# A change to a kernel

A Trainium2 kernel in Tile. Each change is traced through the code before it is run; then its result is given, and at the end why.

## The inputs

From the reference program:

~~~python
kernel_name = 'mk_gnn_preln_d2_gnn_r8_21e7b8'
~~~

The reference program's inputs, by name, type and shape:

~~~text
x: float32 [12500, 256]
src: int32 [200000]
dst: int32 [200000]
edge_weight: float32 [200000]
edge_weight1: float32 [200000, 1]
L0_gnn_weight: float32 [256, 256]
L1_gnn_Wq: float32 [256, 256]
L1_gnn_bq: float32 [256]
L1_gnn_Wk: float32 [256, 256]
L1_gnn_bk: float32 [256]
L1_gnn_Wv: float32 [256, 256]
L1_gnn_bv: float32 [256]
L1_gnn_Wo: float32 [256, 256]
L1_gnn_bo: float32 [256]
~~~

## The kernel

This version passes the check below. Parts that the changes do not touch are left out, as marked.

~~~python
import math
from contextlib import ExitStack
import concourse.bass as bass
from concourse import mybir
from concourse.masks import make_identity
F32 = mybir.dt.float32
I32 = mybir.dt.int32
U8 = mybir.dt.uint8
I16 = mybir.dt.int16
ALU = mybir.AluOpType
AF = mybir.ActivationFunctionType
AX = mybir.AxisListType
PSUM = bass.MemoryType.PSUM
DRAM = bass.MemoryType.DRAM
N, E, D, H, DH = 12500, 200000, 256, 8, 32
P = 128
G = 512
W = G // P
NG = (E + G - 1) // G
NBLK = (NG + P - 1) // P
TAIL = E - (NG - 1) * G
NPT = 3
NS = NPT * P
NB = 8
# ... lines 25 to 27 left out
PRE0 = 4
HC = 4
BIAS = 49152
SB = 4
SMT = ((-1, 0), (1, 1), (1, 2), (2, 2), (3, 0), (3, 0), (3, 2), (3, 2), (3, 2), (4, 0))
NQ = (N + P - 1) // P
# ... lines 34 to 47 left out
HR, CT = 38, 3
NHT = 4 * HR
GS = [(P - HR) * 4 // CT, P, P]
NGS = sum(GS)
# ... lines 52 to 58 stand in the diff
SCALE = float(DH) ** -0.5
def blk(g):
    return g // P, g % P
def sblk(g):
    b = 0
    while g >= GS[b]:
        g -= GS[b]
# ... lines 66 to 70 left out
class Gnn:
    def __init__(self, tc, ins, out):
        self.tc, self.nc, self.i, self.out = tc, tc.nc, ins, out
    def consts(self, cp):
# ... lines 75 to 77 left out
        it = cp.tile([P, P], I32, name="it")
# ... lines 79 to 81 left out
        ic = cp.tile([P, 1], I32, name="ic")
# ... lines 83 to 88 left out
        nc.vector.tensor_scalar(self.trash, self.pcol, float(N), None, op0=ALU.add)
# ... lines 90 to 94 left out
        nc.vector.tensor_reduce(self.selg, self.ident[:nb, :nb].rearrange("p (g h) -> p g h", h=H), op=ALU.add, axis=AX.X)
        nc.vector.tensor_reduce(self.selh, self.ident[:nb, :nb].rearrange("p (g h) -> p h g", h=H), op=ALU.add, axis=AX.X)
# ... lines 97 to 99 left out
    def sort_consts(self, it, ic):
        nc, kp = self.nc, self.k0
        ev = kp.tile([P, 1], I32, name="ev")
        nc.vector.tensor_scalar(ev, ic, 1, None, op0=ALU.bitwise_and)
        self.sgn = kp.tile([P, 1], F32, name="sgn")
        nc.vector.tensor_scalar(self.sgn, ev, -2.0, 1.0, op0=ALU.mult, op1=ALU.add)
        gr = kp.tile([P, P], I32, name="gr")
        nc.vector.tensor_scalar(gr, it, 1, None, op0=ALU.logical_shift_right)
        nc.vector.tensor_tensor(gr, gr, it, op=ALU.bitwise_xor)
        self.turn = kp.tile([P, 7, P], F32, name="turn")
        for j in range(7):
            bt = kp.tile([P, P], I32, name="bt", bufs=2)
            nc.vector.tensor_scalar(bt, gr, j, 1, op0=ALU.logical_shift_right, op1=ALU.bitwise_and)
            nc.vector.tensor_scalar(self.turn[:, j], bt, -2.0, 1.0, op0=ALU.mult, op1=ALU.add)
        self.iop = self.tp.tile([P, G], F32, name="iop")[:, :P]
        nc.vector.tensor_copy(self.iop, self.iof)
    def load_group_rows(self, t, v, b, pad):
        nc = self.nc
        if b < NBLK - 1:
            nc.sync.dma_start(t, v[b * P * G:(b + 1) * P * G].rearrange("(p e) -> p e", e=G))
            return
        r = NG - 1 - b * P
# ... lines 122 to 125 left out
        if pad:
            nc.sync.dma_start(t[r:r + 1, TAIL:, None],
                              bass.AP(tensor=v.tensor, offset=v.offset + E - 1, ap=[[1, 1], [0, G - TAIL], [1, 1]]))
    def cols(self, rows, ng, outs):
        nc = self.nc
        pc = self.tp.tile([P, G], F32, name="tps", bufs=2).rearrange("p (w e) -> p w e", e=P)
        for w in range(W):
            nc.tensor.transpose(pc[:, w, :ng], rows[:ng, w * P:(w + 1) * P], self.ident[:ng, :ng])
        for o in outs:
            nc.scalar.copy(o[:, :ng, :].rearrange("p g w -> p w g"), pc[:, :, :ng])
    def prep_a(self, b):
        nc, cp, wp = self.nc, self.kp, self.wp
        ng = min(P, NG - b * P)
        si = wp.tile([P, G], I32, name="si", bufs=1)
        self.load_group_rows(si, self.i["src"], b, True)
        di = wp.tile([P, G], I32, name="di", bufs=1)
        self.load_group_rows(di, self.i["dst"], b, True)
        ei = wp.tile([P, G], F32, name="W")
        self.load_group_rows(ei, self.i["edge_weight"], b, False)
        if b < NPT:
            ki = wp.tile([P, G], I32, name="ki", bufs=1)
            nc.vector.tensor_scalar(ki, si, float(BIAS), None, op0=ALU.add)
            if b == 0:
                nc.vector.tensor_scalar(ki[:HR], ki[:HR], float(HBIAS - BIAS), None, op0=ALU.add)
# ... lines 150 to 155 left out
    def prep_c(self, b):
        nc, cp, wp = self.nc, self.kp, self.wp
# ... lines 158 to 165 left out
        nc.vector.tensor_scalar(gb[:, 3:4], df[:, 0:1], 1.0, None, op0=ALU.add)
        for j, c, o in ((4, PACE * (1 + 1e-5), -OL - 1), (5, PACE * (1 - 1e-5), OU)):
            v = gb[:, j:j + 1]
            nc.vector.tensor_scalar(v, self.pcol, c, c * (b * P + o), op0=ALU.mult, op1=ALU.add)
            nc.vector.tensor_scalar(v, v, 0.0, None, op0=ALU.max)
            nc.vector.tensor_scalar(v, v, v, None, op0=ALU.mult)
        nc.vector.tensor_scalar(gb[:, 0:1], df[:, 0:1], gb[:, 4:5], float(N - P), op0=ALU.max, op1=ALU.min)
        nc.vector.tensor_scalar(gb[:, 6:7], df[:, 0:1], gb[:, 4:5], gb[:, 5:6], op0=ALU.max, op1=ALU.min)
        gi = cp.tile([P, 7], I32, name=f"gi{b}")
# ... lines 175 to 185 left out
        l0 = self.l0r = self.k0.tile([P, G], F32, name="l0r")
# ... lines 187 to 191 left out
    def sort(self, b):
        nc, wp, tp = self.nc, self.wp, self.tp
# ... lines 194 to 196 left out
        def stage(d, flip=False, kp=None, vp=None, rows=False):
# ... lines 198 to 213 left out
            m = wp.tile([P, G // 2], I32, name="m").rearrange("p (n m) -> p n m", m=e)
# ... lines 215 to 225 left out
        def turned(t, apart=False):
# ... lines 227 to 230 left out
        for k in range(1, 10):
            stage(1 << (k - 1), True)
            yield
            for j in range(k - 2, -1, -1):
                stage(1 << j)
                yield
        for k in range(10, 17):
            own = b == 0 and k == 16
            kt, vt = turned(K, own), turned(V, own)
            K = wp.tile([P, G], F32, name="K")
            nc.vector.tensor_tensor(K.rearrange("p (w e) -> p w e", e=P), kt.rearrange("p (w e) -> p w e", e=P),
                                    self.turn[:, k - 10][:, None, :].to_broadcast([P, W, P]), op=ALU.mult)
            V = wp.tile([P, G], F32, name="W")
            nc.scalar.copy(V, vt)
            for j in range(k - 10, -1, -1):
                stage(1 << j, vp=vt if j == k - 10 else None, rows=True)
                yield
            if own:
                for d in (P, 2 * P):
                    stage(d, rows=True)
                    yield
            if k == 16:
                break
            kt, vt = turned(K), turned(V)
            K = wp.tile([P, G], F32, name="K")
            nc.scalar.copy(K, kt)
            V = wp.tile([P, G], F32, name="W")
            nc.scalar.copy(V, vt)
            stage(G // 2, kp=kt, vp=vt)
            yield
            for j in range(7, -1, -1):
                stage(1 << j)
                yield
        k0 = self.k0
        dT = k0.tile([P, G], I32, name=f"dT{b}")
        ki = K.bitcast(I32)
        nc.vector.tensor_scalar(dT, ki, (1 << 14) - 1, None, op0=ALU.bitwise_and)
        sp = wp.tile([P, G], I32, name="sp", bufs=1)
        nc.vector.tensor_scalar(sp, ki, 14, None, op0=ALU.logical_shift_right)
        sf = wp.tile([P, G], F32, name="spf", bufs=1)
        nc.vector.tensor_copy(sf, sp)
# ... lines 272 to 277 stand in the diff
        nc.scalar.copy(eT, V)
        yield
        rows = turned(sf)
        bc = wp.tile([P, 1], F32, name="bc", bufs=1)
        nc.vector.tensor_reduce(bc, rows, op=ALU.min, axis=AX.X)
        nc.vector.memset(bc[0:1], float(BIAS))
        gs = k0.tile([P, 1], I32, name=f"gs{b}")
        far = None
        if b == 1:
            far = k0.tile([P, 4], F32, name="far")
            nc.vector.tensor_scalar(far[:, 0:1], self.pcol, BPACE, float(BIAS - BM), op0=ALU.mult, op1=ALU.add)
            nc.vector.tensor_scalar(far[:, 1:2], far[:, 0:1], 2.0 * BM, None, op0=ALU.add)
            nc.vector.tensor_scalar(far[:, 2:3], bc, far[:, 0:1], far[:, 1:2], op0=ALU.max, op1=ALU.min)
            nc.vector.tensor_tensor(far[:, 3:4], far[:, 2:3], bc, op=ALU.not_equal)
            bc = far[:, 2:3]
        nc.vector.tensor_scalar(gs, bc, -float(BIAS), None, op0=ALU.add)
# ... lines 294 to 300 left out
        yield
# ... lines 302 to 304 left out
        fm = wp.tile([P, 4], F32, name="fm", bufs=1)
        nc.vector.tensor_reduce(fm[:, 0:1], cs, op=ALU.max, axis=AX.X)
        nc.vector.tensor_scalar(cs, cs, self.pcol, None, op0=ALU.is_equal)
        nc.vector.tensor_reduce(fm[:, 1:2], sT, op=ALU.max, axis=AX.X)
        nc.vector.tensor_scalar(fm[:, 2:3], bs[:, P - 1:], float(N - P + BIAS), None, op0=ALU.is_lt)
        nc.vector.tensor_scalar(fm[:, 3:4], fm[:, 1:2], float(P - 1), None, op0=ALU.is_gt)
        nc.vector.tensor_scalar(fm[:, 0:1], fm[:, 0:1], float(P), None, op0=ALU.is_gt)
        nc.vector.tensor_tensor(fm[:, 2:3], fm[:, 2:3], fm[:, 3:4], op=ALU.max)
        if far is not None:
            nc.vector.tensor_tensor(fm[:, 2:3], fm[:, 2:3], far[:, 3:4], op=ALU.max)
        nc.vector.tensor_tensor(self.fl[:, b, 0:1], fm[:, 0:1], fm[:, 2:3], op=ALU.max)
        self.part[b] = dT, eT, sT, gs, cs
# ... lines 317 to 320 left out
    def paced(self, B, at, n, first, pace, bias, margin):
        nc = self.nc
        lo = self.wp.tile([P, G], F32, name="pf", bufs=1)
        for j in range(0, n, P):
            m = min(P, n - j)
            nc.vector.tensor_scalar(lo[:, j:j + m], self.iof[:, :m], pace, bias - margin + pace * j, op0=ALU.mult, op1=ALU.add)
        nc.vector.tensor_tensor(B, at, lo[:, :n], op=ALU.max)
        nc.vector.tensor_scalar(lo[:, :n], lo[:, :n], 2.0 * margin, None, op0=ALU.add)
        nc.vector.tensor_tensor(B, B, lo[:, :n], op=ALU.min)
        nc.vector.tensor_tensor(lo[:, :n], B, at, op=ALU.not_equal)
        nc.vector.tensor_reduce(self.fm[:, first:first + 1], lo[:, :n], op=ALU.max, axis=AX.X)
        nc.vector.tensor_scalar(self.fm[:, first + 1:first + 2], B[:, n - 1:n], float(N - P + bias), None, op0=ALU.is_lt)
    def tile_bases(self, dT, sf, eT, turned):
        nc, k0, wp, tp = self.nc, self.k0, self.wp, self.tp
        rows = turned(sf)
        bc = wp.tile([P, W], F32, name="bc4", bufs=1)
        nc.vector.tensor_reduce(bc, rows.rearrange("p (w e) -> p w e", e=P), op=ALU.min, axis=AX.X)
        br = tp.tile([P, G], F32, name="tps", bufs=2)
        for w in range(W):
            nc.tensor.transpose(br[:, w * P:(w + 1) * P], bc[:, w:w + 1].to_broadcast([P, P]), self.ident)
        sT = k0.tile([P, G], F32, name="sT0")
        nc.scalar.copy(self.in_order(sT), self.by_col(sf))
# ... lines 343 to 348 stand in the diff
        self.paced(B, bs[:, NHT:].rearrange("p (j i) -> p j i", i=CT)[:, :, 0], n, 0, CPACE, BIAS, CM)
        gs = k0.tile([1, n], I32, name="gs0")
        nc.vector.tensor_scalar(gs, B[0:1], -float(BIAS), None, op0=ALU.add)
        st = sT[:, NHT:].rearrange("p (j i) -> p j i", i=CT)
        nc.vector.tensor_tensor(st, st, B[:, :, None].to_broadcast([P, n, CT]), op=ALU.subtract)
        cs = k0.tile([P, n], F32, name="cs0")
        self.part[0] = dT, eT, sT, gs, cs
        yield
        nc.vector.memset(cs[:, 0:1], -1.0)
        nc.vector.tensor_sub(cs[:, 1:], B[:, 1:], B[:, :n - 1])
        nc.vector.tensor_reduce(self.fm[:, 2:3], cs, op=ALU.max, axis=AX.X)
        nc.vector.tensor_scalar(cs, cs, self.pcol, None, op0=ALU.is_equal)
        self.hb = bs
    def hot_prep(self):
# ... lines 363 to 368 stand in the diff
        self.gh = k0.tile([1, n], I32, name="gh")
        nc.vector.tensor_scalar(self.gh, B[0:1], -float(HBIAS), None, op0=ALU.add)
        nc.vector.tensor_tensor(sT[:, :n], sT[:, :n], B, op=ALU.subtract)
        nc.vector.tensor_reduce(fm[:, 6:7], sT, op=ALU.max, axis=AX.X)
        mv = self.mv = self.cew.rearrange("p g w -> p (g w)")[:, :n]
        nc.vector.tensor_sub(bs[:, 1:n], B[:, 1:], B[:, :n - 1])
        nc.vector.tensor_reduce(fm[:, 5:6], bs[:, 1:n], op=ALU.max, axis=AX.X)
        nc.vector.tensor_tensor(mv[:, 1:], sT[:, :n - 1], bs[:, 1:n], op=ALU.is_equal)
        nc.vector.tensor_tensor(mv[:, 1:], mv[:, 1:], eT[:, :n - 1], op=ALU.mult)
        nd = self.nd = self.csf.rearrange("p g w -> p (g w)")[:, P + P // 2:P + P // 2 + n]
        nc.vector.tensor_scalar(self.in_order(nd), self.by_col(dT)[:, :, :, :HR], -1.0, None, op0=ALU.mult)
        nc.vector.tensor_reduce(fm[:, 7:8], nd, op=ALU.min, axis=AX.X)
        nc.vector.tensor_scalar(fm[:, 7:8], fm[:, 7:8], -1.0, None, op0=ALU.mult)
# ... lines 382 to 388 stand in the diff
        if i == 0:
            self.hx[c] = self.wp.tile([P, HC, D], F32, name="xh", bufs=3)
        v = self.hv[j] = nc.sync.value_load(self.gh[0:1, j:j + 1], min_val=max(0, int(HPACE * j - HM) - 1),
                                            max_val=min(N - 1, int(HPACE * j + HM) + 2))
        nc.sync.dma_start(self.hx[c][:, i], self.A[1][bass.ds(v, P), :])
    def hot_ones(self, j):
        nc = self.nc
        _, eT, sT, _, _ = self.part[0]
        h = self.ho[j] = self.wp.tile([P, D], F32, name="h", bufs=3)
        nc.scalar.activation(h[:, :P], self.iof, AF.Abs, bias=self.nd[:, j:j + 1])
        nc.scalar.activation(h[:, :P], h[:, :P], AF.Relu, bias=1.0, scale=-1.0)
        nc.vector.tensor_scalar(h[:, P:], self.iop, sT[:, j:j + 1], eT[:, j:j + 1], op0=ALU.is_equal, op1=ALU.mult)
    def hot_pair(self, j):
        nc = self.nc
        ps = self.hp[j] = self.tp.tile([P, G], F32, name="pt", bufs=1)
        h = self.ho[j]
        nc.tensor.matmul(ps[:, :P], h[:, :P], h[:, P:], start=True, stop=(j == 0))
        if j:
            nc.tensor.matmul(ps[:, 0:1], self.ho.pop(j - 1)[:, :P], self.mv[:, j:j + 1], start=False, stop=True)
# ... lines 408 to 414 stand in the diff
        self.nc.vector.tensor_add(x, self.hp.pop(j)[:, D:], x)
    def hot_store(self, j):
        c, i = divmod(j, HC)
        self.nc.sync.dma_start(self.AH[bass.ds(self.hv.pop(j), P), :], self.hx[c][:, i])
# ... lines 419 to 424 left out
        nc, wp = self.nc, self.wp
# ... lines 426 to 430 left out
    def ln_root(self, mv, r):
        sd = self.wp.tile([P, 2], F32, name="sd", bufs=5)
        self.nc.scalar.activation(sd[:r, 0:1], mv[:r, 1:2], AF.Sqrt, bias=self.eps[:r])
# ... lines 434 to 438 left out
    def ln_norm(self, xt, h, sd, r):
        self.nc.scalar.activation(h[:r], xt[:r], AF.Relu, bias=sd[:r, 1:2], scale=sd[:r, 0:1])
    def load_l0(self, g):
        nc, wp = self.nc, self.wp
        b, p = blk(g)
        v = nc.sync.value_load(self.gi[b][p:p + 1, 0:1], min_val=int((PACE * (g - OL - 1)) ** 2) - 2, max_val=N - P)
        hw = wp.tile([P, D], F32, name="hw")
        nc.sync.dma_start(hw, self.HW[bass.ds(v, P), :])
        sr = wp.tile([P, W, P], I16, name="sr")
        nc.sync.dma_start(sr.rearrange("p w e -> p (w e)"),
                          bass.AP(tensor=self.SR.tensor, offset=self.SR.offset + p * G, ap=[[0, P], [1, G]]))
        self.ld[g] = hw, sr
    def bank(self):
        return self.tp.tile([P, G], F32, name="pg", bufs=2)
    def group_l0(self, g):
        nc, wp = self.nc, self.wp
        p = blk(g)[1]
        hw, sr = self.ld.pop(g)
        S = wp.tile([P, W, P], F32, name="S", bufs=1)
# ... lines 458 to 461 left out
        for w in range(W):
            nc.vector.tensor_scalar(oh[:, w], self.iop, self.cl0[:, p, w:w + 1], self.cew[:, p, w:w + 1],
# ... lines 464 to 468 left out
        idx = wp.tile([P, W], I32, name="idx")
        nc.vector.tensor_tensor(idx, tr, self.csf[:, p], op=ALU.max)
        yield
        pct = self.bank().rearrange("p (w e) -> p w e", e=P)
        for w in range(W):
            nc.tensor.matmul(pct[:, w], oh[:, w], S[:, w], start=True, stop=True)
        yield
        ct = wp.tile([P, W, P], F32, name="ct", bufs=1)
        nc.scalar.copy(ct, pct)
        ms = wp.tile([P, W, D], F32, name="ms")
        for a in range(W // 2):
            pm = self.bank().rearrange("p (c d) -> p c d", d=D)
            for c in range(2):
                nc.tensor.matmul(pm[:, c], ct[:, 2 * a + c], hw, start=True, stop=True)
            yield
            nc.scalar.copy(ms[:, 2 * a:2 * a + 2], pm)
        for w in range(W):
            yield
            nc.gpsimd.indirect_dma_start(
                out=self.A[0], out_offset=bass.IndirectOffsetOnAxis(ap=idx[:, w:w + 1], axis=0),
                in_=ms[:, w], in_offset=None, compute_op=ALU.add)
    def hidden(self):
        nc, wp, tp = self.nc, self.wp, self.tp
# ... lines 492 to 499 stand in the diff
        def load(c):
            X[c] = wp.tile([P, HC, D], F32, name="xh", bufs=3)
            v, n = rows(self.i["x"], c)
            nc.sync.dma_start(X[c][:, :n], v)
            if N - (c * HC + n) * P < P and n < HC:
                nc.sync.dma_start(X[c][:N % P, n], self.i["x"][N - N % P:N])
        def tile_of(i):
            return divmod(i, HC) + (min(P, N - i * P),)
        def last(i):
            return i % HC == HC - 1 or i == nt - 1
        def stats(i):
            c, j, r = tile_of(i)
            if j == 0:
                M[c] = wp.tile([P, HC, 2], F32, name="mv4", bufs=4)
                if nt - c * HC <= HC:
                    nc.vector.memset(M[c], 1.0)
            k = chunks.index(c) + 1
            if j == 1 and k < nch:
                load(chunks[k])
            if j < HC - 1:
                nc.scalar.activation(junk[:r], X[c][:r, j], AF.Copy, scale=-1.0 / D, accum_out=M[c][:r, j, 0:1])
            else:
                st = wp.tile([P, 6], F32, name="st")
                nc.vector.bn_stats(st[:r], X[c][:r, j])
                nc.vector.bn_aggr(M[c][:r, j], st[:r])
                nc.vector.tensor_tensor(M[c][:r, j], M[c][:r, j], unit[:r], op=ALU.mult)
            T[i] = {}
        def square(i):
            c, j, r = tile_of(i)
            if j < HC - 1:
                nc.scalar.activation(junk[:r], X[c][:r, j], AF.Square, bias=M[c][:r, j, 0:1], accum_out=M[c][:r, j, 1:2])
        def root(i):
            c, j, r = tile_of(i)
            if last(i):
                R[c] = wp.tile([P, HC], F32, name="sd4", bufs=3)
                nc.scalar.activation(R[c][:, :j + 1], M[c][:, :j + 1, 1], AF.Sqrt, bias=self.eps, scale=1.0 / D)
        def scale(i):
            c, j, r = tile_of(i)
            if last(i):
                nc.vector.reciprocal(R[c][:, :j + 1], R[c][:, :j + 1])
# ... lines 540 to 549 stand in the diff
            r = tile_of(i)[2]
            ht = T[i]["ht"] = wp.tile([P, 2, P], F32, name="ht", bufs=3)
# ... lines 552 to 558 stand in the diff
            c, j, r = tile_of(i)
            if j == 0:
                Y[c] = wp.tile([P, HC, D], F32, name="yh")
            nc.scalar.activation(Y[c][:r, j], T.pop(i)["ph"][:r], AF.Copy, scale=R[c][:r, j:j + 1])
# ... lines 563 to 568 stand in the diff
        unit = self.k0.tile([P, 2], F32, name="unit")
        nc.vector.memset(unit[:, 0:1], -1.0)
# ... lines 571 to 581 stand in the diff
        return [(w * P + p, w * P + p) for w in range(W)]
    def load_s(self, g):
        nc = self.nc
# ... lines 585 to 592 stand in the diff
        oh = self.ohs[g] = self.wp.tile([P, W, P], F32, name="ohs")
        for w, (_, t) in enumerate(self.tiles(b, p)):
            c = slice(t, t + 1)
            self.nc.vector.tensor_scalar(oh[:, w], self.iop, sT[:, c], eT[:, c], op0=ALU.is_equal, op1=ALU.mult)
    def sum_s(self, g, mid=None):
        nc = self.nc
        b, p = sblk(g)
        oh, hg = self.ohs.pop(g), self.hg.pop(g)
        pg = self.pgs[g] = self.bank()[:, :D]
        n = len(self.tiles(b, p))
        for w in range(n):
            if p and w == n - 1:
                nc.tensor.matmul(pg[0:1], self.part[b][4][:, p:p + 1], self.wn[g - 1], start=False, stop=False)
            nc.tensor.matmul(pg, oh[:, w], hg[:, w], start=(w == 0), stop=(w == n - 1))
            if w == 1 and mid is not None:
                mid()
        self.wn.pop(g - 1, None)
    def window_s(self, g):
        b, p = sblk(g)
        gs = self.part[b][3]
        pace, m = ((CPACE, CM), (BPACE, BM), (0, N))[b]
        v = self.base[g] = self.nc.sync.value_load(gs[0:1, p:p + 1] if b == 0 else gs[p:p + 1, 0:1],
                                                   min_val=max(0, int(pace * p - m) - 1),
                                                   max_val=min(N - 1, int(pace * p + m) + 2))
        if b == 1:
            assert self.hs == NHT or HPACE * self.hs - HM - 3 > BPACE * p + BM + 3 + P
        tw = self.tw[g] = self.wp.tile([P, D], F32, name="tw", bufs=4)
        self.nc.sync.dma_start(tw, (self.A[0], self.AH, self.A[2])[b][bass.ds(v, P), :])
    def carry_s(self, g):
        b, p = sblk(g)
        if p < GS[b] - 1:
            wn = self.wn[g] = self.wp.tile([P, D], F32, name="wn")
            self.nc.scalar.copy(wn, self.pgs[g])
    def store_s(self, g):
        nc = self.nc
        ws = self.wp.tile([P, D], F32, name="ws", bufs=4)
        nc.vector.tensor_add(ws, self.pgs.pop(g), self.tw.pop(g))
        v = self.base.pop(g)
# ... lines 631 to 635 left out
        nc.sync.dma_start(self.A[1 + b][bass.ds(v, P), :], to)
        self.ss = g + 1
    def project_s(self, t):
        nc, wp, tp, X = self.nc, self.wp, self.tp, self.X
        def turn(X):
            X["pt"] = tp.tile([P, G], F32, name="pt", bufs=1)[:, :D].rearrange("p (k e) -> p k e", e=P)
            for k in range(2):
                nc.tensor.transpose(X["pt"][:, k], X["h"][:, k * P:(k + 1) * P], self.ident)
# ... lines 644 to 647 left out
        def stats(X):
            X["mv"] = self.ln_stats(X["x"], P)
        def root(X):
            X["sd"] = self.ln_root(X["mv"], P)
        def scale(X):
            self.ln_scale(X["sd"], X["mv"], P)
        def norm(X):
            X["h"] = wp.tile([P, D], F32, name="h", bufs=3)
            self.ln_norm(X["x"], X["h"], X["sd"], P)
        def turned(X):
# ... lines 658 to 660 left out
        def put(X):
# ... lines 662 to 668 left out
    def init_table(self, k, eng):
# ... lines 670 to 673 left out
        for j in range(ZC):
            s = slice(j * n, (j + 1) * n)
            yield lambda s=s: eng.dma_start(tv[:, s], xv[:, s])
    def zero_agg(self, z, eng):
# ... lines 678 to 681 left out
        for j in range(0, q, nz):
            n = min(nz, q - j)
            yield lambda j=j, n=n: eng.dma_start(av[:, j * w:(j + n) * w], z[:, :n * w])
        yield lambda: eng.dma_start(self.AG[P * q:], z[:m, :w])
    def prep_b(self):
        nc, cp, wp = self.nc, self.kp, self.wp
# ... lines 688 to 705 left out
        self.bias = self.wk.tile([P, 2, D], F32, name="bias", bufs=1)
# ... lines 707 to 711 left out
    def rows(self, t, c, n):
        return t[:NR0].rearrange("(p j) d -> p j d", p=P)[:, c * n:(c + 1) * n]
    def project(self):
        nc, wp, tp = self.nc, self.wp, self.tp
        for i in range(NQ):
# ... lines 717 to 724 left out
            pt = tp.tile([P, 2, P], F32, name="pt", bufs=2)
# ... lines 726 to 752 left out
        nc, wp = self.nc, self.wp
# ... lines 754 to 760 left out
        T, r = self.ot[i], min(P, N - i * P)
# ... lines 762 to 764 left out
        nc, wp = self.nc, self.wp
# ... lines 766 to 770 left out
    def out_turn(self, i):
        T, r = self.ot[i], min(P, N - i * P)
        T["at"] = self.wp.tile([P, 2, P], F32, name="at", bufs=1)
        self.normed_cols(T["an"], T["at"], r)
    def normed_cols(self, an, at, r):
        nc = self.nc
        pt = self.tp.tile([P, 2, D], F32, name="pq", bufs=3)[:, 0].rearrange("p (k e) -> p k e", k=2)
# ... lines 778 to 781 left out
        T, r = self.ot[i], min(P, N - i * P)
        T["po"] = self.mixed(T["at"], r)
    def out_add(self, i):
        T, r = self.ot[i], min(P, N - i * P)
# ... lines 786 to 812 left out
    def prep_s(self, b):
        nc, wp = self.nc, self.wp
# ... lines 815 to 819 left out
        pf = wp.tile([P, G], F32, name="pf", bufs=1)
# ... lines 821 to 834 left out
        nc.vector.tensor_scalar(t, sl, 0.0, float(QW), op0=ALU.is_equal, op1=ALU.mult)
# ... lines 836 to 843 left out
        nc.vector.tensor_tensor(t, pf, df, op=ALU.not_equal)
# ... lines 845 to 854 left out
        nc.vector.tensor_tensor(t, pf, df, op=ALU.is_gt)
        nc.vector.tensor_tensor(bad, bad, t, op=ALU.max)
        late = wp.tile([P, 2], F32, name="late")
# ... lines 858 to 865 left out
        nc.vector.tensor_scalar(t, self.l0r, 0.0, None, op0=ALU.is_lt)
        nc.vector.tensor_tensor(bad[:ng], bad[:ng], t[:ng], op=ALU.max)
        nc.vector.tensor_reduce(self.fl[:, b, 0:1], bad, op=ALU.max, axis=AX.X)
    def load_l1(self, g):
        nc, wp = self.nc, self.wp
        b, p = blk(g)
        i = g % SB
        if i == 0:
            ns = min(SB, NG - g)
# ... lines 875 to 886 left out
        for w in range(W):
            nc.gpsimd.indirect_dma_start(out=kv[:, w], out_offset=None, in_=self.KV,
                                         in_offset=bass.IndirectOffsetOnAxis(ap=self.csi[b][:, p, w:w + 1], axis=0))
# ... lines 890 to 894 left out
        nc.scalar.activation(oht, sl, AF.Abs, bias=self.npcol[:QW])
        nc.scalar.activation(oht, oht, AF.Relu, bias=1.0, scale=-1.0)
# ... lines 897 to 903 left out
        nc.scalar.activation(oh, oh, AF.Relu, bias=1.0, scale=-1.0)
        self.oh[g] = oh
    def similarity(self, g):
        nc, wp, tp = self.nc, self.wp, self.tp
# ... lines 908 to 920 left out
    def softmax_steps(self, k):
        nc, wp, tp = self.nc, self.wp, self.tp
        nb = min(NB, NG - k * NB)
        R = nb * H
        T = {}
# ... lines 926 to 954 left out
        def to_cols():
            pp = T["pp"] = tp.tile([P, W, NB, H], F32, name="pp", bufs=2)
# ... lines 957 to 973 left out
        nc, wp, tp = self.nc, self.wp, self.tp
# ... lines 975 to 1049 left out
    def merge_steps(self):
        nc, wp, tp = self.nc, self.wp, self.tp
        NR = 2 * NG
        KB = (NR + P - 1) // P
        R0 = NR - (KB - 1) * P
        pd = self.PD
        T = {}
# ... lines 1057 to 1063 left out
        def rows(k):
            return slice(R0 + (k - 1) * P, R0 + k * P) if k else slice(0, R0)
        def loads():
            pdr = self.NSL.rearrange("p b g w -> p (b g w)")[:, :KB * P]
            S = self.CI.rearrange("p b g w -> p (b g w)")[:, :KB * P].bitcast(F32).rearrange("p (k e) -> p k e", k=KB)
# ... lines 1069 to 1113 left out
        def factor_cols():
            pf = T["pf"] = tp.tile([P, G], F32, name="ps", bufs=1)[:, :KB * H].rearrange("p (k h) -> p k h", h=H)
# ... lines 1116 to 1122 left out
        def own_rows():
            T["xr"] = big(KB * D, KB)
            for k in range(KB):
                r = size(k)
                nc.gpsimd.indirect_dma_start(
                    out=T["xr"][:r, k], out_offset=None, in_=self.A[NPT],
                    in_offset=bass.IndirectOffsetOnAxis(ap=T["nid"][:r, k:k + 1], axis=0))
# ... lines 1130 to 1172 left out
    def output(self):
        nc, wp, tp = self.nc, self.wp, self.tp
        X, AN, O, AT = {}, {}, {}, {}
        def head(i):
# ... lines 1177 to 1190 left out
            pt = tp.tile([P, 2, P], F32, name="ptc", bufs=2)
            for k in range(2):
                nc.tensor.transpose(pt[:, k], AN[c][:, j, k * P:(k + 1) * P], self.ident)
            at = AT[i] = wp.tile([P, 2, P], F32, name="at")
            nc.scalar.copy(at, pt)
        def tail(i):
            c, j = divmod(i, CJ)
            at = AT.pop(i)
# ... lines 1199 to 1220 left out
    def flags(self):
        nc, wp = self.nc, self.wp
        r = wp.tile([P, 2], F32, name="flr")
        nc.vector.tensor_reduce(r, self.fl.rearrange("p b c -> p c b"), op=ALU.max, axis=AX.X)
        pt = self.tp.tile([P, G], F32, name="pt", bufs=1)[:2, :P]
        nc.tensor.transpose(pt, r, self.ident)
        m = wp.tile([2, 1], F32, name="flm")
        nc.vector.tensor_reduce(m, pt, op=ALU.max, axis=AX.X)
# ... lines 1229 to 1233 left out
        nc, wp = self.nc, self.wp
# ... lines 1235 to 1240 left out
    def gather(self, name, tab, idx, width):
        t = self.wp.tile([SW, width], F32, name=name, bufs=1)
        self.nc.gpsimd.indirect_dma_start(out=t, out_offset=None, in_=tab,
                                          in_offset=bass.IndirectOffsetOnAxis(ap=idx[:, 0:1], axis=0))
        return t
    def row_of(self, col):
        pt = self.tp.tile([SW, SW], F32, name="prow", bufs=1)
        self.nc.tensor.transpose(pt, col.to_broadcast([SW, SW]), self.ident[:SW, :SW])
        return pt
    def same(self, idx):
        nc, wp = self.nc, self.wp
        f = wp.tile([SW, 1], F32, name="sff", bufs=1)
        nc.vector.tensor_copy(f, idx)
        S = wp.tile([SW, SW], F32, name="sS", bufs=1)
# ... lines 1255 to 1259 left out
        first = wp.tile([SW, 1], I32, name="sfirst", bufs=1)
        nc.vector.tensor_tensor(first, cnt, f, op=ALU.max)
# ... lines 1262 to 1268 left out
        nc.gpsimd.indirect_dma_start(out=tab, out_offset=bass.IndirectOffsetOnAxis(ap=first[:, 0:1], axis=0),
                                     in_=t, in_offset=None, compute_op=ALU.add)
    def rest_l0(self):
        tc, nc, I = self.tc, self.nc, self.i
        with tc.tile_pool(name="ws", bufs=1) as self.wp, \
                tc.tile_pool(name="ps", bufs=1, space=PSUM) as self.tp:
            for f in self.init_table(NPT, nc.sync):
                f()
            with tc.For_i(0, E // SW, 1) as i:
# ... lines 1278 to 1280 left out
                S, first = self.same(si)
                self.add_rows(self.A[NPT], S, first, msg, D)
    def rest_l1(self):
        tc, nc, I = self.tc, self.nc, self.i
        with tc.tile_pool(name="ws", bufs=1) as self.wp, \
                tc.tile_pool(name="ps", bufs=1, space=PSUM) as self.tp:
# ... lines 1287 to 1296 left out
            with tc.For_i(0, E // SW, 1) as i:
# ... lines 1298 to 1303 left out
                nc.vector.tensor_reduce(sim, q.rearrange("p (h d) -> p h d", h=H), op=ALU.add, axis=AX.X)
                nc.sync.dma_start(self.SS[bass.ds(i * SW, SW), :], sim)
                S, first = self.same(di)
                nc.vector.tensor_scalar(S, S, 1.0, -NEG, op0=ALU.subtract, op1=ALU.mult)
                new = wp.tile([SW, H], F32, name="snew")
                for hh in range(H):
                    t = wp.tile([SW, SW], F32, name="smx")
                    nc.vector.tensor_tensor(t, self.row_of(sim[:, hh:hh + 1]), S, op=ALU.add)
                    nc.vector.tensor_reduce(new[:, hh:hh + 1], t, op=ALU.max, axis=AX.X)
                nc.vector.tensor_tensor(new, new, old, op=ALU.max)
                nc.gpsimd.indirect_dma_start(out=self.MT, out_offset=bass.IndirectOffsetOnAxis(ap=first[:, 0:1], axis=0),
                                             in_=new, in_offset=None)
            with tc.For_i(0, E // SW, 1) as i:
                si, di = self.edge_cols(i, (("s", I["src"], I32), ("d", I["dst"], I32)))
# ... lines 1318 to 1320 left out
                nc.sync.dma_start(sim, self.SS[bass.ds(i * SW, SW), :])
                nc.vector.tensor_sub(sim, sim, m)
                pv = wp.tile([SW, D + H], F32, name="spv")
                nc.scalar.activation(pv[:, D:], sim, AF.Exp, scale=SCALE)
# ... lines 1325 to 1327 left out
                S, first = self.same(di)
                self.add_rows(self.AG, S, first, pv, D + H)
    def layer0(self):
        tc, nc = self.tc, self.nc
        ET = mybir.EngineType
        with tc.tile_pool(name="k0", bufs=1) as self.k0, tc.tile_pool(name="w0", bufs=2) as self.wp, \
                tc.tile_pool(name="p0", bufs=1, space=PSUM) as self.tp:
# ... lines 1335 to 1338 left out
            self.w0 = self.k0.tile([P, 2, D], F32, name="w0")
            self.ld, self.part, self.hg, self.ohs, self.pgs, self.wn, self.tw, self.base, self.X = [{} for _ in range(9)]
            fill = list(self.init_table(0, nc.sync)) + [
                lambda t=t: nc.sync.dma_start(t[N:], self.zrow) for t in self.A + [self.AH]]
            fill2 = list(self.zero_agg(self.z[:, :D + H], nc.sync))
            todo = {}
            def at(t, *fs):
                todo.setdefault(t, []).extend(fs)
            for b in range(NBLK):
                at(154 + 20 * b, lambda b=b: self.prep_s(b))
            at(132, lambda: nc.sync.dma_start(self.Q[N:], self.zrow))
            at(133, lambda: nc.sync.dma_start(self.KV[N:], self.z[:, :2 * D]))
            at(1, self.hot_prep)
            at(240, self.prep_b)
            at(292, self.flags)
            def fills(n):
                for _ in range(n):
                    if fill:
                        fill.pop(0)()
            with tc.manual_schedule(engines={ET.SP, ET.PE, ET.DVE, ET.Activation, ET.Pool}):
                self.prep_a(0)
                self.KS = self.sort(0)
                next(self.KS)
# ... lines 1362 to 1373 stand in the diff
                    if s == 24:
                        for g in range(NS, NS + 2):
                            self.load_l0(g)
                        gs = list(range(NS, NG))
                    if s > 28:
                        if live is None and gs:
                            g = gs.pop(0)
                            live = self.group_l0(g)
                        if live is not None and next(live, self) is self:
                            live = None
                            if gs and gs[0] + 1 < NG:
                                self.load_l0(gs[0] + 1)
                    if s > 0:
                        fills(2)
# ... lines 1388 to 1401 stand in the diff
                        self.prep_a(b + 1)
                        self.prep_c(b + 1)
                        job = self.sort(b + 1)
                    if t < NGS:
                        if t + PRE0 < NGS:
                            self.load_s(t + PRE0)
# ... lines 1408 to 1411 left out
                    if job is not None and p > 3:
                        quota += 1.2 if b == 0 else 1.14
                        while quota >= 1.0:
                            quota -= 1.0
# ... lines 1416 to 1421 stand in the diff
                        self.store_s(t - 1)
                    if b == 2 and p == 0:
                        for g in range(t, t + 3):
                            self.window_s(g)
                    if hq:
                        self.hot_store(hq[0])
                        self.hs = hq.pop(0) + 1
                    while hl < min(NHT, due + 2) and t >= H0 - 2:
                        assert self.ss == GS[0] or CPACE * self.ss - CM - 3 > HPACE * hl + HM + 3 + P
                        self.hot_load(hl)
                        if hl == 0:
                            self.hot_ones(0)
                        hl += 1
                    todo_hot = due > (self.hs + len(hq))
                    mid = None
                    if todo_hot:
                        hj = self.hs
                        hq.append(hj)
                        mid = lambda: self.hot_pair(hj)
                    if t < NGS:
                        self.sum_s(t, mid)
                    if todo_hot:
# ... lines 1444 to 1454 stand in the diff
        tc, nc = self.tc, self.nc
        SP = mybir.EngineType.SP
        self.df, self.gb, self.gi, self.csi, self.nsl = {}, {}, {}, {}, {}
        with ExitStack() as es:
            cp = es.enter_context(tc.tile_pool(name="c", bufs=1))
            self.dp = es.enter_context(tc.tile_pool(name="dram", bufs=1, space=DRAM))
            self.kp = cp
            self.KV = self.dp.tile([N + P, 2 * D], F32, name="KV")
            self.Q = self.dp.tile([N + P, D], F32, name="Q")
# ... lines 1464 to 1469 stand in the diff
            self.PR = self.dp.tile([2 * NG, D + H], F32, name="PR")
            self.MT = self.dp.tile([N + P, H], F32, name="MT")
            self.SS = self.dp.tile([E, H], F32, name="SS")
            self.AG = self.dp.tile([N + P, D + H], F32, name="AG")
            self.NSL = cp.tile([P, NBLK, P, W], F32, name="nsl")
            self.CI = cp.tile([P, NBLK, P, W], I32, name="ci")
            self.ME = self.dp.tile([NBLK * 2 * P], F32, name="ME")
            self.fl = cp.tile([P, NBLK, 2], F32, name="fl")
            self.hx, self.hv, self.ho, self.hp, self.ha, self.hs, self.ss = {}, {}, {}, {}, {}, 0, 0
            self.pm = cp.tile([H, NBT * NB * 2], F32, name="pm")
            self.AH = self.dp.tile([N + P, D], F32, name="acch")
            self.A = [self.dp.tile([N + P, D], F32, name=f"acc{k}") for k in range(NPT + 1)]
            with tc.tile_pool(name="wk", bufs=1) as self.wk:
                self.layer0()
                hook(self, "l0")
                with tc.If(self.flag(0) > 0):
                    self.rest_l0()
                    with tc.tile_pool(name="wB", bufs=2) as self.wp, \
                            tc.tile_pool(name="pB", bufs=1, space=PSUM) as self.tp:
                        self.project()
            hook(self, "b")
            with tc.tile_pool(name="w1", bufs=2) as self.wp, tc.tile_pool(name="p1", bufs=1, space=PSUM) as self.tp:
# ... lines 1492 to 1495 left out
            with tc.If(self.flag(1) > 0):
                self.rest_l1()
                hook(self, "m")
                with tc.tile_pool(name="w3", bufs=3) as self.wp, tc.tile_pool(name="p3", bufs=1, space=PSUM) as self.tp:
# ... lines 1500 to 1522 left out
~~~

## The check

Each version is built for the chip and then run in the instruction-level simulator with its race detector on. The run must end, and the outputs must be finite and agree with the reference within bounds. A version can fail by a data race, a semaphore race, a deadlock, NaN or inf, wrong values, a read of memory that it has not written, or a refusal by the build. The simulator fills memory that was never written with NaN and refuses most reads of bytes that still belong to an earlier tile. Tile gives a tile its slot at its first write; tiles of one tag take their slots in the order in which the code first writes them, while other ready work may be reordered; a deadlock over slots is found when the kernel is built.

## Change 1, to the kernel above

~~~diff
--- before.py
+++ after.py
@@ -52,7 +52,9 @@
 HBIAS = BIAS - 16384
 CPACE, HPACE, BPACE = N / GS[0], N / NHT, N / P
 CM, HM, BM = 160, 240, 130
-H0, H1 = 66, 236
+H0, H1 = 81, 236
+NHA = 12
+HT0, HT1 = 5, 92
 NEG = -3.0e38
 EPS = 1e-5
 SW = 125
@@ -272,6 +274,8 @@
         eT = k0.tile([P, G], F32, name=f"eT{b}")
         if b == 0:
             nc.scalar.copy(self.in_order(eT), self.by_col(V))
+            self.dA = self.l0r.bitcast(I32)
+            nc.vector.tensor_scalar(self.dA, dT, float(NHA * P - 1), None, op0=ALU.min)
             yield
             yield from self.tile_bases(dT, sf, eT, turned)
             return
@@ -343,6 +347,7 @@
         bs = wp.tile([P, G], F32, name="sf", bufs=1)
         nc.scalar.copy(self.in_order(bs), self.by_col(br))
         self.fm = k0.tile([P, 9], F32, name="fm0")
+        nc.vector.memset(self.fm, 0.0)
         nc.vector.memset(bs[:, NHT:NHT + 1], float(BIAS))
         n = GS[0]
         B = self.cl0.rearrange("p g w -> p (g w)")[:, :n]
@@ -363,6 +368,9 @@
         nc, k0, wp = self.nc, self.k0, self.wp
         dT, eT, sT, _, _ = self.part[0]
         bs, fm, n = self.hb, self.fm, NHT
+        far = wp.tile([P, G], F32, name="pf", bufs=1)
+        nc.vector.tensor_tensor(far, dT, self.dA, op=ALU.not_equal)
+        nc.vector.tensor_reduce(fm[:, 8:9], far, op=ALU.max, axis=AX.X)
         nc.vector.memset(bs[:, 0:1], float(HBIAS))
         B = self.csf.rearrange("p g w -> p (g w)")[:, :n]
         self.paced(B, bs[:, :n], n, 3, HPACE, HBIAS, HM)
@@ -382,7 +390,7 @@
         nc.vector.tensor_scalar(fm[:, 6:8], fm[:, 6:8], float(P - 1), None, op0=ALU.is_gt)
         nc.vector.tensor_scalar(fm[:, 5:6], fm[:, 5:6], float(P), None, op0=ALU.is_gt)
         nc.vector.tensor_scalar(fm[:, 2:3], fm[:, 2:3], float(P), None, op0=ALU.is_gt)
-        nc.vector.tensor_reduce(self.fl[:, 0, 0:1], fm[:, :8], op=ALU.max, axis=AX.X)
+        nc.vector.tensor_reduce(self.fl[:, 0, 0:1], fm, op=ALU.max, axis=AX.X)
     def hot_load(self, j):
         nc = self.nc
         c, i = divmod(j, HC)
@@ -408,7 +416,7 @@
         a = self.ha[j] = self.wp.tile([P, 2, P], F32, name="ht", bufs=3)
         nc.scalar.copy(a[:, 0], ps[:, :P])
     def hot_apply(self, j):
-        self.nc.tensor.matmul(self.hp[j][:, D:], self.ha.pop(j)[:, 0], self.w0[:, 0], start=True, stop=True)
+        self.nc.tensor.matmul(self.hp[j][:, D:], self.ha.pop(j)[:, 0], self.hr, start=True, stop=True)
     def hot_add(self, j):
         c, i = divmod(j, HC)
         x = self.hx[c][:, i]
@@ -492,8 +500,12 @@
         nt = (N + P - 1) // P
         X, Y, T, M, R = {}, {}, {}, {}, {}
         nch = (nt + HC - 1) // HC
-        chunks = list(range(nch - 2, nch)) + list(range(nch - 2))
+        na = NHA // HC
+        first = list(range(nch - 2, nch)) + list(range(na))
+        chunks = first + list(range(na, nch - 2))
         seq = [i for c in chunks for i in range(c * HC, min(nt, (c + 1) * HC))]
+        ns = sum(min(nt, (c + 1) * HC) - c * HC for c in first)
+        late = set(seq[ns:])
         def rows(t, c):
             n = min(HC * P, N - c * HC * P) // P
             return t[c * HC * P:(c * HC + n) * P].rearrange("(k p) d -> p k d", p=P), n
@@ -540,10 +552,14 @@
         def norm(i):
             c, j, r = tile_of(i)
             h = T[i]["h"] = wp.tile([P, D], F32, name="h", bufs=3)
-            nc.gpsimd.tensor_scalar(h[:r], X[c][:r, j], M[c][:r, j, 0:1], None, op0=ALU.add)
+            if i in late:
+                nc.scalar.activation(h[:r], X[c][:r, j], AF.Identity, bias=M[c][:r, j, 0:1])
+            else:
+                nc.gpsimd.tensor_scalar(h[:r], X[c][:r, j], M[c][:r, j, 0:1], None, op0=ALU.add)
         def turn(i):
             r = tile_of(i)[2]
-            pt = T[i]["pt"] = tp.tile([P, G], F32, name="pt", bufs=1)[:, :D].rearrange("p (k e) -> p k e", e=P)
+            T[i]["pp"] = tp.tile([P, G], F32, name="pt", bufs=1)
+            pt = T[i]["pt"] = T[i]["pp"][:, :D].rearrange("p (k e) -> p k e", e=P)
             for k in range(2):
                 nc.tensor.transpose(pt[:, k, :r], T[i]["h"][:r, k * P:(k + 1) * P], self.ident[:r, :r])
         def turned(i):
@@ -552,7 +568,7 @@
             nc.scalar.activation(ht[:, :, :r], T[i]["pt"][:, :, :r], AF.Relu)
         def mult(i):
             r = tile_of(i)[2]
-            ph = T[i]["ph"] = self.bank()[:, :D]
+            ph = T[i]["ph"] = T[i]["pp"][:, D:] if i in late else self.bank()[:, :D]
             for k in range(2):
                 nc.tensor.matmul(ph[:r], T[i]["ht"][:, k, :r], self.w0[:, k], start=(k == 0), stop=(k == 1))
         def put(i):
@@ -563,6 +579,8 @@
             if j == HC - 1 or i == nt - 1:
                 v, n = rows(self.HW, c)
                 nc.sync.dma_start(v, Y[c][:, :n])
+                if c < na:
+                    nc.sync.dma_start(rows(self.HA, c)[0], Y[c][:, :n])
                 if r < P:
                     nc.sync.dma_start(self.HW[N - r:N], Y[c][:r, n])
         junk = tp.tile([P, G], F32, name="kp", bufs=1)[:, :D]
@@ -571,11 +589,23 @@
         nc.vector.memset(unit[:, 1:2], float(D))
         load(chunks[0])
         fs = ((turned, 6), (put, 8), (turn, 5), (mult, 7), (norm, 4), (scale, 4), (stats, 0), (square, 2), (root, 3))
-        for s in range(nt + 8):
+        for s in range(ns + 8):
             for f, k in fs:
-                if 0 <= s - k < nt:
+                if 0 <= s - k < ns:
                     f(seq[s - k])
             yield
+        self.ready = True
+        yield
+        junk = wp.tile([P, W, P], F32, name="ct", bufs=1).rearrange("p w e -> p (w e)")[:, :D]
+        ls = ((mult, 7, 0), (stats, 0, 1), (square, 2, 1), (put, 7, 1), (root, 3, 1), (scale, 4, 1), (norm, 5, 1),
+              (turn, 6, 2), (turned, 6, 2))
+        n = nt - ns
+        for s in range(n + 7):
+            for pos in range(3):
+                for f, k, at in ls:
+                    if at == pos and 0 <= s - k < n:
+                        f(seq[ns + s - k])
+                yield
     def tiles(self, b, p):
         if b == 0:
             return [(tile_col(t), t) for t in range(NHT + CT * p, NHT + CT * p + CT)]
@@ -585,8 +615,9 @@
         b, p = sblk(g)
         hg = self.hg[g] = self.wp.tile([P, W, D], F32, name="hg", bufs=PRE0 + 2)
         for w, (c, _) in enumerate(self.tiles(b, p)):
-            nc.gpsimd.indirect_dma_start(out=hg[:, w], out_offset=None, in_=self.HW,
-                                         in_offset=bass.IndirectOffsetOnAxis(ap=self.part[b][0][:, c:c + 1], axis=0))
+            ix, tab = (self.part[b][0], self.HW) if b else (self.dA, self.HA)
+            nc.gpsimd.indirect_dma_start(out=hg[:, w], out_offset=None, in_=tab,
+                                         in_offset=bass.IndirectOffsetOnAxis(ap=ix[:, c:c + 1], axis=0))
     def onehot_s(self, g):
         b, p = sblk(g)
         _, eT, sT, _, _ = self.part[b]
@@ -1362,12 +1393,13 @@
                 self.prep_c(0)
                 nc.sync.dma_start(self.w0, self.i["L0_gnn_weight"].rearrange("(k p) o -> p k o", p=P))
                 fills(2)
-                rest = [self.KS, self.hidden()]
-                s, gs, live = 0, [], None
-                while rest or live:
-                    for f in list(rest):
-                        if (f is self.KS or s * 85 % 100 < 85) and next(f, self) is self:
-                            rest.remove(f)
+                self.ready, HT = False, self.hidden()
+                s, gs, live, going = 0, [], None, True
+                while going or live or gs or not self.ready:
+                    if going:
+                        going = next(self.KS, self) is not self
+                    if not self.ready:
+                        next(HT)
                     if s == 3:
                         self.prep_a(NPT)
                         self.prep_c(NPT)
@@ -1388,14 +1420,24 @@
                     s += 1
                 for g in range(PRE0):
                     self.load_s(g)
-                nc.sync.dma_start(self.w0[:, 0], self.HW[:P])
+                self.hr = self.wp.tile([P, D], F32, name="hw")
+                nc.sync.dma_start(self.hr, self.HA[:P])
                 self.onehot_s(0)
                 for g in range(2):
                     self.window_s(g)
-                job, quota, hq, hl = None, 0.0, [], 0
+                job, quota, hq, hl, late, made = None, 0.0, [], 0, True, 0
+                def table(pos, t):
+                    nonlocal late, made
+                    goal = (3 * (NQ - NHA - 2 - HC) + 21) * (t - HT0 + 1) / (HT1 - HT0)
+                    while late and made < goal and (pos is None or made % 3 == pos):
+                        made += 1
+                        late = next(HT, self) is not self
+                        if pos is not None:
+                            break
                 for t in range(NGS + 6):
                     b, p = sblk(t) if t < NGS else (NPT, t - NGS)
                     due = min(NHT, max(0, round((t - H0) * NHT / (H1 - H0))))
+                    table(0, t)
                     if hq:
                         self.hot_add(hq[0])
                     if p == 2 and b + 1 < NPT:
@@ -1416,6 +1458,7 @@
                             if next(job, self) is self:
                                 job, quota = None, 0.0
                                 break
+                    table(1, t)
                     if t + 2 < NGS and (sblk(t + 2)[0] < 2 or b == 2 and p > 0):
                         self.window_s(t + 2)
                     if 0 < t <= NGS:
@@ -1444,11 +1487,13 @@
                         self.hot_apply(hj)
                         if hj + 1 < NHT:
                             self.hot_ones(hj + 1)
+                    table(2, t)
                     self.project_s(t)
                     for f in todo.get(t, []):
                         f()
                     if t >= 122 and t % 2 == 0 and fill2:
                         fill2.pop(0)()
+                    assert not late or t < GS[0] - PRE0 - 3
                 assert self.hs == NHT and not hq
                 assert job is None and not fill and not fill2
     def run(self, hook=lambda k, n: None):
@@ -1464,6 +1509,7 @@
             self.HT = self.dp.tile([P, 2, N + P], F32, name="HT")
             self.SR = self.dp.tile([NG - NS, G], I16, name="SR")
             self.HW = self.dp.tile([N, D], F32, name="HW")
+            self.HA = self.dp.tile([NHA * P, D], F32, name="HA")
             self.SL = self.dp.tile([NG, G], U8, name="SL")
             self.MK = self.dp.tile([NG, G + 4], F32, name="MK")
             self.PD = self.dp.tile([NBLK * 2 * P], F32, name="PD")
~~~

### Trace

1. Hunks in order.
- Constants: H0 goes from 66 to 81. NHA=12, HT0=5 and HT1=92 are new.
- sort: `self.dA` is a bitcast of `l0r`; it receives dT clamped to 1535.
- tile_bases: memset of fm (9 columns). hot_prep: `far` (tag pf) flags clamped indices in column 8. The final reduce takes all 9 columns.
- hot_apply: the rhs becomes `self.hr`.
- hidden: split into an early part (`first`) and a late part. Late tiles normalise on ScalarE, and `mult` writes the upper half of the same `pt` bank. An HA copy is added. A second loop has three yields per step. The new junk sits on tag ct.
- load_s: b=0 reads HA through dA.
- layer0: new loop condition, hr on tag hw, `table(pos, t)` called three times per t, and an assert.
- run: HA in DRAM, [1536, 256].

2. Early part of hidden. nt = 98 and nch = 25, so `first` = [23, 24, 0, 1, 2]. Tiles: 4+2+12 = 18 = ns. The loop runs 26 steps; the last put (k=8) is at s=25. `self.ready = True` comes on the next resume, followed by a yield. Does the driver loop stop early? `while going or live or gs or not self.ready` keeps going while the sort runs. The sort has 45 yields for k=1..9 alone, so s passes 24 and gs is filled. This closes.

3. HA coverage: chunks 0, 1 and 2 are each full (512 rows), so `rows(self.HA, c)[0]` covers 1536 rows. dA is at most 1535, and hr reads rows 0 to 127. All rows are written before the first load_s, in an order Tile tracks. A larger index raises flag column 8. This closes at `float(NHA * P - 1)`.

4. dA shares bytes with l0r, which prep_s compares with 0.0 at t≥154. The lines that write l0r and the middle of prep_s are left out, so whether it is rewritten there cannot be seen. The tile's reads by load_s for b=0 end at t=115, before t=154.

5. The second `junk` is a rebinding that the closures stats and square see. Tag ct is used otherwise only by group_l0, and all of those have ended (`live` and `gs` are empty). The Identity activation with a [r,1] bias pointer is an ordinary ScalarE form. For the late `mult`, `pp[:, D:]` is 256 fp32 in the same bank as pt. The ScalarE read of pt precedes the matmul through ht, and the transposes write bits over other columns. `start=True` clears bits only, as the Trainium skill's PSUM page states, so pt's data stays. This closes.

6. Pace of `table`. The goal is (3*80+21)*(t-4)/87 = 3*(t-4). At t=5 the goal is 3: table(0), table(1) and table(2) each advance once. So late step s = t-5, with position 0, 1 and 2 at the three calls. n = 80 gives 87*3 = 261 yields, the last at t=91. At t=92 one more `next` returns self and late becomes False. The assert limit is 120-4-3 = 113, so it holds. HW is read by b=1 loads only from t=116. This closes.

7. Do late tiles overlap the hot pipeline? Hot starts by `due = round((t-81)*152/155)`. At t=82 due is 1, and at t=83 it is 2. `hot_load(0)` with `hot_ones(0)` runs at t=79 (`t >= H0 - 2`). Late norm (k=5) runs for s up to 84, i.e. t=89; late turn (k=6) up to t=90. So from t=82 to 90 both run, and they share tag `pt` (bufs=1) and tag `h` (bufs=3).

8. Order inside t=82: table(0) mult; table(1) norm, writing h (call it N82); sum_s with `mid` = hot_pair(0), writing pt as hp[0]; `hot_apply(0)` into hp[0][:, D:]; `hot_ones(1)`, writing a new h; then table(2): turn and turned. In t=83: table(0), then `hot_add(hq[0])`, the last reader of hp[0].

9. Tag pt. The turn at table(2,82) makes a new `pt` with one buffer. Its transposes need hp[0] released, and the last access is `self.hp.pop(j)[:, D:]` in hot_add(0) on VectorE, written later in the code. That alone need not close a cycle: on TensorE hot_add needs only hot_apply, which stands ahead of the transposes. What stands ahead of hot_add on VectorE decides it.

10. Tag h, three slots.
- A late h is written at table(1,t) and last read by turn at table(2,t+1).
- The hot h of j=0 (H0) is written at t=79 and last read by `self.ho.pop(j - 1)` in hot_pair(1) at t=83.
- t=79: N78, N79 and H0 are held; N78 frees at table(2,79).
- t=80: N79, H0, N80; t=81: N80, H0, N81. Each frees its oldest late tile at table(2).
- t=82: after table(1), H0, N81 and N82 are held. N81's reader is the turn at table(2,82).
- `hot_ones(hj + 1)` stands before `table(2, t)`, so H1 is a fourth tile while all three slots are occupied.

11. The cycle. H1's first write is the ScalarE Abs in hot_ones(1); it waits for a slot. H0 frees only through hot_pair(1) at t=83. N82 frees through table(2,83). The earliest is N81, through the transposes at table(2,82). Those wait for pt, held by hp[0] until hot_add(0). On VectorE, hot_add(0) stands behind hot_ones(1)'s `nc.vector.tensor_scalar(h[:, P:], ...)`, which writes H1 and needs its slot. So H1 waits for N81's turn, that turn waits for hot_add(0), and hot_add(0) waits behind H1's VectorE write.

12. Could reordering break it? The code runs inside `tc.manual_schedule(engines={SP, PE, DVE, Activation, Pool})`, so VectorE and TensorE order is as written. Could hp[0] be freed earlier? hot_store and hot_add both come at t=83, so no. In the former version hidden had finished before the main loop, and project_s's own pt turn belongs to the tail, so this mix of tags is new.

13. Weighing. Steps 2 to 6 close, apart from the unseen l0r lines. Steps 9 to 11 give a closed wait at t=82 with concrete slots, independent of data, and it would be met while the kernel is being built, before any values exist. The only softness is whether the manual order is strict. The forecast is a slot deadlock over `h` and `pt`.

Verdict before the run: it deadlocks (chance of passing: 8 in 100).

### Result

The version deadlocked.

~~~text
DeadlockException: Deadlock detected!
Tile h_7393 (needed by I-7394, InstActivation from kernel.py::406) is waiting for a slot of tag 'h' (without tag= or offset=, a tile's tag is its name) of pool 'w0' (bufs=3); all of that tag's slots are held by h_7171, h_7301, h_7357.
Tile pt_7397 (needed by I-7398, InstMatmult from kernel.py::564) is waiting for a slot of tag 'pt' (without tag= or offset=, a tile's tag is its name) of pool 'p0' (bufs=1); all of that tag's slots are held by pt_7386.
Tile hg_7592 (needed by I-7595, InstDMACopy from kernel.py::619) is waiting for a slot of tag 'hg' (without tag= or offset=, a tile's tag is its name) of pool 'w0' (bufs=6); all of that tag's slots are held by hg_7102, hg_7197, hg_7271, hg_7329, hg_7405, hg_7487.
If the tiles on a line above must be live at the same time, raise bufs= for their tag or give some of them another tag.
  line 1565, in kernel: with tile.TileContext(nc) as tc:
~~~

## Trying a fix

Step 11 found this cycle. `h_7393` is H1 from `hot_ones(1)`; `h_7171`, `h_7301`, `h_7357` are H0, N81, N82; `pt_7397` is the turn at t=82, blocked by `pt_7386`, hp[0]. The `hg` line is backlog. `hot_ones(j + 1)` must follow `hot_add(j)` on VectorE.

~~~diff
--- before.py
+++ after.py
@@ -1441,4 +1441,6 @@
                     if hq:
                         self.hot_add(hq[0])
+                        if hq[0] + 1 < NHT:
+                            self.hot_ones(hq[0] + 1)
                     if p == 2 and b + 1 < NPT:
                         self.prep_a(b + 1)
@@ -1486,6 +1488,4 @@
                     if todo_hot:
                         self.hot_apply(hj)
-                        if hj + 1 < NHT:
-                            self.hot_ones(hj + 1)
                     table(2, t)
                     self.project_s(t)
~~~

`hot_add(0)` now frees pt without waiting for H1; the turn frees N81, and H1 takes its slot. N83 then waits for H0, freed by `hot_pair(1)`, whose pt comes from the `put` ahead of N83 on ScalarE. The pattern repeats until t=89, with three `h` buffers and no added space. The `xh` handovers at t=79 and t=84 also resolve. The left-out lines, chiefly around `l0r` and `carry_s`, remain the main risk. Chance of passing: 77 in 100.

The patched version passed the check.

The pass confirms that building one-hot `j + 1` after `hot_add(j)` breaks the wait; the patched version was not run on a chip. The fault is cured and change 1 is kept. What is given up is the head start of `hot_ones(j + 1)`, on the later trips too. "must follow" is too strong: the cycle also needs the shared `pt` and the limit of three `h` slots. The forecast's `l0r` and `carry_s` doubts rest on left-out lines.

## Why change 1 failed

The rule that decides is that, in a manually ordered kernel, a write which waits for a slot must not stand, on its own engine, ahead of an instruction on which the release of every slot of its tag depends. It follows from the stated slot order, the engine order kept by `manual_schedule`, and the message.

In the earlier passing kernel, `while rest or live:` finished `hidden` before the main loop, so no late tile held `h` or needed `pt` there.

On a chip. The build stops while the instructions are being ordered, so no program exists and nothing reaches a chip.

The trace in hindsight. Steps 9 to 11 decided it, and they hold. Recounted: 18 early and 80 late tiles; 261 yields, the last at t=91; due = 1 at t=82 and 2 at t=83; three `h` tiles held.

Step 12's "belongs to the tail" rests on left-out lines of `project_s`; step 4's `l0r` doubt also stays on left-out lines. The result settles step 13's softness about strict order for this cycle. The patched version keeps the clamped `dA` in `l0r`, and its check raised nothing against it.

To carry over. When a manually ordered kernel interleaves a producer with a pipeline that uses the same tags, list the live tiles of each tag at the first overlapping trip. Then follow each release through the engine queues, to see whether it stands behind any write into the waiting tile, on whichever engine, or behind an instruction that needs such a write.
